# A change to a kernel

A Trainium2 kernel in raw Bass. Each change is traced through the code before it is run; then its result is given, and at the end why.

## The kernel

This version passes the check below. Parts that the changes do not touch are left out, as marked.

~~~python
from contextlib import ExitStack
import concourse.bass as bass
from concourse import mybir
F32 = mybir.dt.float32
F32R = mybir.dt.float32r
ACT = mybir.ActivationFunctionType
ALU = mybir.AluOpType
AX = mybir.AxisListType
P = 128
EPS = 1e-5
TOP_EPS = 1e-6
WINDOW = 128
MASKED = 1e30
# ... lines 14 to 30 stand in the diff
    BATCHES, TOK, D = x.shape
    EX = router.shape[0]
    HEADS = 16
    HD = D // HEADS
    C = D // P
    NG = BATCHES // PAIR
    PLACES = 4
    ROWS = PLACES * HD
    UNITS = HEADS // 2
    FUNITS = PAIR * EX // 2
    TOK2 = PAIR * TOK
# ... lines 42 to 46 left out
    def active(i, stage):
        return not isinstance(i, int) or 0 <= i - stage < NG
    STAGE_OF = {n: stage for n, stage, _ in BANK_USERS}
    BANK_OF = {n: k for n, _, k in BANK_USERS}
    def nth(i, name):
        return i - STAGE_OF[name] + 1
    def bank_of(name):
        return BANK_OF[name]
    def freed(i, name):
        g = i - STAGE_OF[name]
        unit = int(name[1:]) if name[1:].isdigit() else 0
        if name in emptied:
            return emptied[name], g + 1
        if name == "attended":
            return o2_divided, g + 1
        if name == "logits":
# ... lines 63 to 69 left out
        return (first_summed, second_scaled)[unit % 2], EX * g + 2 * (unit // 2 + 1)
    def freed_before(i, name):
        at = [n for n, _, _ in BANK_USERS].index(name)
        if not isinstance(i, int):
            back = next(k for k in range(1, len(BANK_USERS) + 1) if BANK_USERS[at - k][2] == BANK_OF[name])
            return freed(i if back <= at else i - 1, BANK_USERS[at - back][0])
        before = [(k, p) for k in range(i + 1) for p, (_, stage, to) in enumerate(BANK_USERS)
                  if (k, p) < (i, at) and to == BANK_OF[name] and active(k, stage)]
        return freed(before[-1][0], BANK_USERS[before[-1][1]][0]) if before else (r_exped, 0)
    def wait(eng, sem, value):
        if not isinstance(value, int) or value > 0:
            eng.wait_ge(sem, value)
    def wait_alone(eng, sem, value):
        if not isinstance(value, int) or value > 0:
# ... lines 84 to 86 left out
    with stack:
# ... lines 88 to 93 left out
        names = ["q1", "k1", "v1", "o1", "q2", "k2", "v2", "o2"]
        w_dram = dict(zip(names, [wq1, wk1, wv1, wo1, wq2, wk2, wv2, wo2]))
        w_scale = {n: {"q1": SCALE1, "k1": SCALE1, "q2": SCALE2, "k2": -1.0}.get(n, 1.0) for n in names}
        W = {n: sb(f"w_{n}", [P, 2, C, D], F32R) for n in names[:7]}
        W["o2"] = sb("w_o2", [P, 2, PAIR, C, D], F32R)
        WE = sb("w_experts", [P, 2, C, EX * D], F32R)
        router_t = sb("router_t", [P, 2, C, EX], F32R)
        b_dram = {"q1": bq1, "k1": bk1, "q2": bq2, "k2": bk2}
# ... lines 102 to 105 left out
        R_AT = {"v1": 0, "o1": 1, "v2": 2, "o2": 3}
# ... lines 107 to 109 left out
        falling = sb("falling", [P, PAIR, EX])
# ... lines 111 to 121 left out
        v1 = sb("v1", [P, PAIR, D])
        v2_flat = sb("v2", [P, PAIR * HEADS * 2 * HD])
        v2_by_head = v2_flat[:].rearrange("p (b e k) -> p b e k", b=PAIR, e=HEADS)
        o1 = sb("o1", [P, PAIR, D])
        o2 = sb("o2", [P, PAIR, D])
# ... lines 127 to 148 left out
        r_exp = sb("r_exp", [P, PAIR, EX])
        r_sum = sb("r_sum", [P, PAIR])
        r_rsum = sb("r_rsum", [P, PAIR])
        r_p = sb("r_p", [P, PAIR, EX])
        r_rest = sb("r_rest", [P, PAIR, EX])
        r_eq = sb("r_eq", [P, PAIR, EX])
        r_key = sb("r_key", [P, PAIR, EX])
        r_first = sb("r_first", [P, PAIR])
        r_hot = [sb(f"r_hot{j}", [P, PAIR, EX]) for j in range(2)]
# ... lines 158 to 162 left out
        r_wh = [r_eq, sb("r_wh1", [P, PAIR, EX])]
        r_c = sb("r_c", [P, PAIR, EX])
# ... lines 165 to 168 left out
        w_raw.update({"k2": x1[:], "v2": x1_o2[:]})
        o2_raw = [h[2][:], x2[:]]
        router_raw = o1[0:EX, 0, :]
# ... lines 172 to 181 left out
        attended = bank[:, BANK_OF["attended"], :]
        logits = bank[:, BANK_OF["logits"], 0:PAIR * EX].rearrange("p (b e) -> p b e", b=PAIR)
        router_ps = small[:, 128:128 + C * EX].rearrange("p (c e) -> p c e", c=C)
# ... lines 185 to 193 left out
        turned_names = ["turn_ctx", "turn_h1", "turn_o1", "turn_h2", "turn_h3"]
        filled = {n: sem(f"filled_{n}") for n in turned_names + ["turn_r"] + names}
        rounded = {n: sem(f"rounded_{n}") for n in turned_names + list(b_dram)}
        emptied = {n: sem(f"emptied_{n}") for n in turned_names + names}
# ... lines 198 to 212 left out
        emptied["turn_r"] = r_turned
        o2_high, o2_split = sem("o2_high"), sem("o2_split")
        logits_ready, r_maxed, r_exped = sem("logits_ready"), sem("r_maxed"), sem("r_exped")
        r_step, r_tail, routed, bias_routed = sem("r_step"), sem("r_tail"), sem("routed"), sem("bias_routed")
        expert_ready, base_ready, first_summed, second_scaled, second_summed = (
            sem("expert_ready"), sem("base_ready"), sem("first_summed"), sem("second_scaled"), sem("second_summed"))
        passed = {e: sem(f"passed_{n}") for n, e in (("sp", nc.sync.engine), ("pool", nc.gpsimd.engine), ("dve", nc.vector.engine))}
        block = stack.enter_context(nc.Block())
        def e_half(part, k):
            return WE[:, part, k // 2, k % 2 * EX * D // 2:(k % 2 + 1) * EX * D // 2]
# ... lines 223 to 231 left out
        def w_source(n):
            if n == "o2":
# ... lines 234 to 237 left out
        def w_out(n, part):
            if n == "o2":
# ... lines 240 to 253 left out
        def _(sp):
            with nc.allow_non_contiguous_dma("biases by channel, once"):
# ... lines 256 to 262 left out
                for n, b in (("v1", bv1), ("o1", bo1), ("v2", bv2), ("o2", bo2)):
# ... lines 264 to 272 left out
            for k in range(2 * C):
                c, some = k // 2, slice(k % 2 * EX // 2, (k % 2 + 1) * EX // 2)
# ... lines 275 to 282 left out
            def lay_heads(i, g, n, split, target, freed, count=UNITS):
                wait_alone(sp, rounded[n], nth(i, n))
# ... lines 285 to 288 left out
                wait_alone(sp, emptied[n], nth(i, n))
# ... lines 290 to 292 left out
            def iteration(i):
                gp, gs, gc, gr, ge = i - PROJECT, i - SELF, i - CROSS, i - ROUTE, i - EXPERTS
                def lay_k2():
                    if active(i, CROSS):
                        lay_heads(i, gc, "k2", k_split, ks2, cross_scored)
                def lay_q2():
                    if active(i, CROSS):
                        lay_heads(i, gc, "q2", q_split, qs2, cross_scored)
                def lay_k1():
                    if active(i, PROJECT):
                        lay_heads(i, gp, "k1", k_split, ks1_in, k1_laid, 1)
                def lay_q1():
                    if active(i, PROJECT):
                        lay_heads(i, gp, "q1", q_split, qs1, self_scored)
                def load_context():
                    if active(i, SELF):
                        if active(i, CROSS):
                            wait_alone(sp, filled["turn_ctx"], nth(i, "turn_ctx"))
# ... lines 311 to 316 left out
                def spread_w():
                    if active(i, SELF):
# ... lines 319 to 325 left out
                def store():
                    if active(i, EXPERTS):
                        wait_alone(sp, first_summed, EX * (ge + 1))
                        wait_alone(sp, second_summed, EX * (ge + 1))
                        sp.dma_start(out_g[ge], y).then_inc(stored, 16)
# ... lines 331 to 346 left out
        def _(pool):
# ... lines 348 to 357 left out
            for e in range(EX):
                nc.gpsimd.memset(falling[:, :, e:e + 1], float(EX - e)).then_inc(falling_ready, 1)
            nc.gpsimd.memset(minus_half[:], -0.5).then_inc(falling_ready, 1)
            pool.wait_ge(falling_ready, EX + 1)
# ... lines 362 to 375 left out
            def iteration(i):
                gp, gs, gc, gr, ge = i - PROJECT, i - SELF, i - CROSS, i - ROUTE, i - EXPERTS
                def deviation3():
                    if active(i, ROUTE):
# ... lines 380 to 383 left out
                def deviation2():
                    if active(i, SELF):
                        invert_deviation(1, gs)
                def residual2():
                    if active(i, CROSS):
                        pool.wait_ge(x1_ready, gc + 1)
                        wait(pool, x2_ready, gc)
                        add_bias(x1_o2, x1, "o2").then_inc(x1_o2_ready, 1)
                def residual1():
                    if active(i, PROJECT):
                        if isinstance(i, int) and i == PROJECT:
                            pool.wait_ge(bias_in, 4 * 16)
                        pool.wait_ge(x_loaded, 16 * (gp + 1))
                        wait(pool, x1_ready, gp)
                        add_bias(x_o1, x_in, "o1").then_inc(x_o1_ready, 1)
                def sum_second():
                    if not active(i, EXPERTS):
                        return
                    pool.wait_ge(base_ready, ge + 1)
                    for e in range(EX):
                        pool.wait_ge(second_scaled, EX * ge + e + 1)
                        if e:
                            pool.wait_ge(second_summed, EX * ge + e)
                        nc.gpsimd.tensor_tensor(y[:, 1, :], y[:, 1, :], scaled[:, e % 4, :], ALU.add)\
                            .then_inc(second_summed, 1)
                def clear_v2():
                    if isinstance(i, int) and i == PROJECT:
                        pool.wait_ge(w_low, 8 + 2 * C)
                        nc.gpsimd.memset(v2_flat[:], 0.0).then_inc(zeros_ready, 1)
                def clear_operands():
                    if isinstance(i, int) and i == PROJECT:
                        for s in (ks1_in[:].bitcast(F32), qs1[:].bitcast(F32), qs2[:].bitcast(F32), ks2[:].bitcast(F32), rsum1[:]):
                            nc.gpsimd.memset(s, 0.0).then_inc(zeros_ready, 1)
                def normalize1():
                    if active(i, PROJECT):
                        if active(i, CROSS):
                            wait_alone(pool, filled["turn_h2"], nth(i, "turn_h2"))
                        elif active(i - 1, PROJECT):
                            wait_alone(pool, filled["turn_h1"], nth(i - 1, "turn_h1"))
                        normalize(0, gp, x_in)
                def normalize2():
                    if active(i, SELF):
                        if active(i, PROJECT):
                            wait_alone(pool, filled["turn_h1"], nth(i, "turn_h1"))
                        elif active(i, CROSS):
                            wait_alone(pool, filled["turn_h2"], nth(i, "turn_h2"))
                        normalize(1, gs, x1)
                def normalize3():
                    if active(i, ROUTE):
                        normalize(2, gr, x2)
                def lay_k1():
                    if active(i, PROJECT):
                        wait_alone(pool, laid["k1"], MOVES * 16 * (gp + 1))
# ... lines 437 to 439 left out
                def route_weights():
                    if active(i, ROUTE):
# ... lines 442 to 444 left out
                def route_spread():
                    if active(i, ROUTE):
                        pool.wait_ge(r_tail, 4 * gr + 1)
                        nc.gpsimd.tensor_tensor(r_pw[:], r_top[:], r_w[:], ALU.mult).then_inc(r_tail, 1)
                        for j in range(2):
                            nc.gpsimd.tensor_tensor(r_wh[j][:], r_hot[j][:], r_w[:, :, j:j + 1].to_broadcast([P, PAIR, EX]), ALU.mult)\
                                .then_inc(r_tail, 1)
                def route_sum():
                    if active(i, ROUTE):
                        wait_alone(pool, first_summed, EX * gr)
                        wait_alone(pool, second_scaled, EX * gr)
                        pool.wait_ge(r_tail, 4 * gr + 4)
                        nc.gpsimd.tensor_tensor(r_c[:], r_wh[0][:], r_wh[1][:], ALU.add).then_inc(routed, 1)
                        nc.gpsimd.tensor_tensor(r_bias[:], r_pw[:, :, 0], r_pw[:, :, 1], ALU.add).then_inc(bias_routed, 1)
                def base():
                    if active(i, ROUTE):
# ... lines 461 to 464 left out
                        last.then_inc(base_ready, 1)
                def weigh_v():
                    if active(i, SELF):
                        pool.wait_ge(w_spread, 4 * 16 * (gs + 1))
                        if active(i - 1, SELF) and not (isinstance(i, int) and gs == 0):
                            pool.wait_ge(filled["turn_o1"], nth(i - 1, "turn_o1"))
                        nc.gpsimd.tensor_tensor(
                            o1[:].rearrange("p b (g x) -> p (b g) x", x=HD),
                            v1[:].rearrange("p b (g x) -> p (b g) x", x=HD),
# ... lines 474 to 494 left out
        def _(act):
# ... lines 496 to 502 left out
            def high(i, name, target):
                act.wait_ge(filled[name], nth(i, name))
                nc.scalar.activation(target[:, 0].rearrange("p c t -> p (c t)"), bank[:, bank_of(name), :], ACT.Copy)\
                    .then_inc(rounded[name], 1)
            def high_biased(i, name, target):
                if isinstance(i, int) and i == PROJECT:
                    act.wait_ge(bcol_ready, 4)
                act.wait_ge(filled[name], nth(i, name))
# ... lines 511 to 527 left out
            def iteration(i):
                gp, gs, gc, gr, ge = i - PROJECT, i - SELF, i - CROSS, i - ROUTE, i - EXPERTS
                def split_later():
                    if isinstance(i, int) and i == PROJECT:
# ... lines 532 to 536 left out
                def self_exps(u):
                    if active(i, SELF):
                        if isinstance(i, int) and i == SELF and u == 0:
                            act.wait_ge(w_low, 8)
                        wait(act, self_weighed, slot_freed(gs, u))
# ... lines 542 to 544 left out
                def cross_exps(u):
                    if active(i, CROSS):
                        if isinstance(i, int) and i == CROSS and u == 0:
                            act.wait_ge(w_low, 8 + 2 * C)
                        wait(act, cross_turned, slot_freed(gc, u))
                        exps(cross_maxed, cross_exped, gc, u, nmax2, e2, sum2_place, -1.0,
                             bank[:, bank_of(f"c{u}"), :])
                def spread_r():
                    if active(i, CROSS):
                        act.wait_ge(cross_inverted, gc + 1)
                        wait(act, o2_split, gc)
                        nc.scalar.activation(o2[:].rearrange("p b (g x) -> p (b g) x", x=HD),
                                             rsum2[:].rearrange("p b g -> p (b g)").unsqueeze(2)
                                             .to_broadcast([P, PAIR * HEADS, HD]), ACT.Copy).then_inc(r_spread, 1)
                def copy_r():
                    if active(i, CROSS):
                        act.wait_ge(filled["turn_r"], nth(i, "turn_r"))
                        nc.scalar.activation(o2[:].rearrange("p b n -> p (b n)"), bank[:, bank_of("turn_r"), :], ACT.Copy)\
                            .then_inc(r_turned, 1)
                def copy_turned(u):
                    if active(i, CROSS):
                        act.wait_ge(cross_turned, UNITS * gc + u + 1)
                        wait(act, cross_attended, UNITS * gc + u - 1)
# ... lines 568 to 580 stand in the diff
                def router_exps():
                    if active(i, ROUTE):
                        act.wait_ge(r_maxed, gr + 1)
                        for b in range(PAIR):
                            last = nc.scalar.activation(r_exp[:, b, :], logits[:, b, :], ACT.Exp, bias=r_nmax[:, b:b + 1],
                                                        accum_out=r_sum[:, b:b + 1])
                        last.then_inc(r_exped, 1)
                def high_o2():
                    if active(i, ROUTE):
                        act.wait_ge(o2_divided, gr + 1)
                        if active(i - 1, SELF):
                            act.wait_ge(filled["o1"], nth(i - 1, "o1"))
                        nc.scalar.activation(turned_o[:, 0].rearrange("p c t -> p (c t)"),
                                             o2[:].rearrange("p b n -> p (b n)"), ACT.Copy).then_inc(o2_high, 1)
                def high_ctx():
                    if active(i, CROSS):
                        high(i, "turn_ctx", turned_in)
                def high_h2():
                    if active(i, CROSS):
                        high(i, "turn_h2", turned_h)
                def high_k2():
                    if active(i, CROSS):
                        wait(act, laid["k1"], MOVES * 16 * (min(i, NG) if isinstance(i, int) else i))
                        high_biased(i, "k2", k_split)
                def high_q2():
                    if active(i, CROSS):
                        wait(act, laid["q1"], MOVES * 16 * (min(i, NG) if isinstance(i, int) else i))
                        high_biased(i, "q2", q_split)
                def high_h3():
                    if active(i, ROUTE):
                        wait(act, expert_ready, FUNITS * gr)
                        high(i, "turn_h3", turned_h3)
                def high_h1():
                    if active(i, PROJECT):
                        high(i, "turn_h1", turned_in)
                def high_q1():
                    if active(i, PROJECT):
                        if active(i, CROSS):
                            act.wait_ge(laid["q2"], MOVES * 16 * (gc + 1))
                        else:
                            wait(act, laid["q1"], MOVES * 16 * gp)
                        high_biased(i, "q1", q_split)
                def high_k1():
                    if active(i, PROJECT):
                        if active(i, CROSS):
                            act.wait_ge(laid["k2"], MOVES * 16 * (gc + 1))
                        else:
                            wait(act, laid["k1"], MOVES * 16 * gp)
                        high_biased(i, "k1", k_split)
                def high_o1():
# ... lines 631 to 637 stand in the diff
                self_exps(1)
                high_k2()
                scale_second(1)
                self_exps(2)
                high_q2()
                scale_second(2)
                self_exps(3)
                self_exps(4)
                self_exps(5)
                high_h3()
                high_h1()
                scale_second(3)
                self_exps(6)
                router_exps()
                self_exps(7)
                high_k1()
                high_q1()
                split_later()
                cross_exps(0)
                cross_exps(1)
                copy_turned(0)
                cross_exps(2)
                cross_exps(3)
                copy_turned(2)
                cross_exps(4)
                high_o1()
                cross_exps(5)
                copy_turned(4)
                cross_exps(6)
                cross_exps(7)
# ... lines 668 to 673 stand in the diff
            def split_low(some):
                for n in some:
                    dve.wait_ge(w_high, names.index(n) + 1)
                    for to, source, high_part in zip(w_out(n, 1), w_source(n), w_out(n, 0)):
                        last = nc.vector.scalar_tensor_tensor(out=to, in0=source, scalar=w_scale[n], in1=high_part,
                                                              op0=ALU.mult, op1=ALU.subtract)
                    last.then_inc(w_low, 1)
            def low(i, name, target):
                dve.wait_ge(rounded[name], nth(i, name))
                nc.vector.tensor_tensor(target[:, 1].rearrange("p c t -> p (c t)"), bank[:, bank_of(name), :],
                                        target[:, 0].rearrange("p c t -> p (c t)"), ALU.subtract)\
                    .then_inc(emptied[name], 1)
            def low_biased(i, name, target):
                dve.wait_ge(rounded[name], nth(i, name))
# ... lines 688 to 691 left out
                last.then_inc(emptied[name], 1)
# ... lines 693 to 708 left out
            def with_bias(i, name, to, done):
                dve.wait_ge(filled[name], nth(i, name))
                wait(dve, *done)
                nc.vector.tensor_tensor(to[:], in_bank(name),
                                        brow[:, R_AT[name], :].unsqueeze(1).to_broadcast([P, PAIR, D]), ALU.add)\
                    .then_inc(emptied[name], 1)
            def iteration(i):
                gp, gs, gc, gr, ge = i - PROJECT, i - SELF, i - CROSS, i - ROUTE, i - EXPERTS
                def split_first():
                    if isinstance(i, int) and i == PROJECT:
                        split_low(names[:FIRST_WEIGHTS])
                def split_later():
                    if isinstance(i, int) and i == PROJECT:
# ... lines 722 to 727 left out
                        dve.wait_ge(falling_ready, EX)
# ... lines 729 to 733 left out
                def self_max(u):
                    if active(i, SELF):
                        maxima(self_scored, self_maxed, gs, u, nmax1, bank[:, bank_of(f"s{u}"), :])
                def self_invert(u):
                    if active(i, SELF):
# ... lines 739 to 742 left out
                    if active(i, CROSS):
                        wait_alone(dve, cross_scored, UNITS * gc + u + 1)
                        for s in range(4):
                            block = bank[:, bank_of(f"c{u}"), s * P:(s + 1) * P]
                            last = nc.vector.tensor_tensor_reduce(block, block, mask[:], 1.0, MASKED, ALU.add, ALU.min,
                                                                  nmax2[:, u, s:s + 1])
                        last.then_inc(cross_maxed, 1)
                def copy_turned(u):
                    if active(i, CROSS):
                        dve.wait_ge(cross_turned, UNITS * gc + u + 1)
                        wait(dve, cross_attended, UNITS * gc + u - 1)
# ... lines 754 to 767 stand in the diff
                STEPS = 15
                def stepped(n):
                    dve.wait_ge(r_step, STEPS * gr + n)
                def wide(a, n):
                    return a.unsqueeze(2).to_broadcast([P, PAIR, n])
                def router_max():
                    if active(i, ROUTE):
                        dve.wait_ge(logits_ready, gr + 1)
                        nc.vector.tensor_reduce(r_nmax[:], logits, AX.X, ALU.max, negate=True).then_inc(r_maxed, 1)
                def route_total():
                    if active(i, ROUTE):
                        dve.wait_ge(r_exped, gr + 1)
                        nc.vector.reciprocal(r_rsum[:], r_sum[:]).then_inc(r_step, 1)
                def route_share():
                    if active(i, ROUTE):
                        stepped(1)
                        nc.vector.tensor_tensor(r_p[:], r_exp[:], wide(r_rsum[:], EX), ALU.mult).then_inc(r_step, 1)
                def route_top(j):
                    if active(i, ROUTE):
                        stepped(2 + 6 * j)
                        if j == 0:
                            wait(dve, routed, gr)
                        nc.vector.tensor_reduce(r_top[:, :, j], (r_p, r_rest)[j][:], AX.X, ALU.max).then_inc(r_step, 1)
                def route_equal(j):
                    if active(i, ROUTE):
                        stepped(3 + 6 * j)
                        nc.vector.tensor_tensor(r_eq[:], (r_p, r_rest)[j][:], wide(r_top[:, :, j], EX), ALU.is_equal)\
                            .then_inc(r_step, 1)
                def route_key(j):
                    if active(i, ROUTE):
                        stepped(4 + 6 * j)
                        nc.vector.tensor_tensor(r_key[:], r_eq[:], falling[:], ALU.mult).then_inc(r_step, 1)
                def route_place(j):
                    if active(i, ROUTE):
                        stepped(5 + 6 * j)
                        nc.vector.tensor_reduce(r_first[:], r_key[:], AX.X, ALU.max).then_inc(r_step, 1)
                def route_hot(j):
                    if active(i, ROUTE):
                        stepped(6 + 6 * j)
                        nc.vector.tensor_tensor(r_hot[j][:], falling[:], wide(r_first[:], EX), ALU.is_equal).then_inc(r_step, 1)
                def route_rest():
                    if active(i, ROUTE):
# ... lines 810 to 812 left out
                def route_norm():
                    if active(i, ROUTE):
# ... lines 815 to 817 left out
                def route_invert():
                    if active(i, ROUTE):
                        stepped(14)
                        nc.vector.reciprocal(r_rnorm[:], r_norm[:]).then_inc(r_step, 1)
                def low_o2():
                    if active(i, ROUTE):
                        dve.wait_ge(o2_high, gr + 1)
                        nc.vector.tensor_tensor(turned_o[:, 1].rearrange("p c t -> p (c t)"),
                                                o2[:].rearrange("p b n -> p (b n)"),
                                                turned_o[:, 0].rearrange("p c t -> p (c t)"), ALU.subtract)\
                            .then_inc(o2_split, 1)
                def low_ctx():
                    if active(i, CROSS):
                        low(i, "turn_ctx", turned_in)
                def low_h2():
                    if active(i, CROSS):
                        low(i, "turn_h2", turned_h)
                def add_x2():
                    if active(i, ROUTE):
                        dve.wait_ge(filled["o2"], nth(i, "o2"))
                        dve.wait_ge(x1_o2_ready, gr + 1)
                        wait(dve, base_ready, gr)
                        nc.vector.tensor_tensor(x2[:], in_bank("o2"), x1_o2[:], ALU.add).then_inc(emptied["o2"], 1)
                def statistics_x2():
                    if active(i, ROUTE):
                        dve.wait_ge(emptied["o2"], nth(i, "o2"))
                        statistics(2, x2, x2_ready)
                def aggregate_x2():
                    if active(i, ROUTE):
                        aggregate(2, gr, x2_ready)
                def low_k2():
                    if active(i, CROSS):
                        low_biased(i, "k2", k_split)
                def low_q2():
                    if active(i, CROSS):
                        low_biased(i, "q2", q_split)
                def add_v2():
                    if active(i, CROSS):
                        if isinstance(i, int) and i == CROSS:
                            dve.wait_ge(zeros_ready, 6)
                        dve.wait_ge(filled["v2"], nth(i, "v2"))
                        wait(dve, cross_attended, UNITS * gc)
                        for b in range(PAIR):
                            at = b * HEADS * 2 * HD
                            last = nc.vector.tensor_tensor(
                                v2_flat[:, at:at + HEADS * 2 * HD].rearrange("p (m k x) -> p m k x", k=4, x=HD)[:, :, 0:4:3],
                                in_bank("v2")[:, b].rearrange("p (m k x) -> p m k x", k=2, x=HD),
                                brow[:, R_AT["v2"], :].rearrange("p (m k x) -> p m k x", k=2, x=HD), ALU.add)
                        last.then_inc(emptied["v2"], 1)
                def low_h3():
                    if active(i, ROUTE):
                        low(i, "turn_h3", turned_h3)
# ... lines 870 to 876 left out
                def scale_biases():
                    if isinstance(i, int) and i == PROJECT:
# ... lines 879 to 883 left out
                def copy_w_row():
                    if active(i, SELF):
                        dve.wait_ge(self_weighed, UNITS * (gs + 1))
                        wait(dve, w_spread, 4 * 16 * gs)
                        nc.vector.tensor_copy(w_row[:], w_sum.rearrange("p (g t) -> p t g", t=8)).then_inc(w_laid, 1)
                def low_h1():
                    if active(i, PROJECT):
                        low(i, "turn_h1", turned_in)
                def low_q1():
                    if active(i, PROJECT):
                        low_biased(i, "q1", q_split)
                def low_k1():
                    if active(i, PROJECT):
                        low_biased(i, "k1", k_split)
                def low_o1():
                    if active(i, SELF):
                        low(i, "turn_o1", turned_o)
                def add_v1():
                    if active(i, PROJECT):
                        if isinstance(i, int) and i == PROJECT:
                            dve.wait_ge(bias_in, 4 * 16)
                        with_bias(i, "v1", v1, (o1_ready, gp))
                def add_x1():
                    if active(i, SELF):
                        dve.wait_ge(filled["o1"], nth(i, "o1"))
                        dve.wait_ge(x_o1_ready, gs + 1)
                        wait(dve, x1_o2_ready, gs)
                        wait(dve, ln_done[1], gs)
                        nc.vector.tensor_tensor(x1[:], in_bank("o1"), x_o1[:], ALU.add).then_inc(emptied["o1"], 1)
                def statistics_x1():
                    if active(i, SELF):
                        dve.wait_ge(emptied["o1"], nth(i, "o1"))
                        statistics(1, x1, x1_ready)
                def aggregate_x1():
                    if active(i, SELF):
                        aggregate(1, gs, x1_ready)
                def invert_r():
                    if active(i, CROSS):
                        dve.wait_ge(cross_exped, UNITS * (gc + 1))
                        wait(dve, r_spread, gc)
                        nc.vector.reciprocal(rsum2[:], sum2[:]).then_inc(cross_inverted, 1)
                def divide_o2():
                    if active(i, CROSS):
                        wait_alone(dve, cross_attended, UNITS * (gc + 1))
# ... lines 928 to 934 stand in the diff
                low_o2()
                statistics1()
                low_h2()
                sum_first(1)
                self_max(2)
                self_invert(0)
                add_x2()
                aggregate1()
                statistics_x2()
                aggregate_x2()
                sum_first(2)
                low_k2()
                self_invert(1)
                self_max(3)
                low_q2()
                self_invert(2)
                self_max(4)
                self_max(5)
                sum_first(3)
# ... lines 954 to 991 left out
                copy_turned(5)
                add_x1()
                statistics_x1()
                invert_r()
                aggregate_x1()
                route_key(1)
                route_place(1)
                copy_turned(7)
                route_hot(1)
                route_norm()
# ... lines 1002 to 1007 stand in the diff
            pe.wait_ge(ident_ready, 1)
            PRODUCTS = ((0, 0), (0, 1), (1, 0))
            def turn(i, name, source):
                wait(pe, *freed_before(i, name))
                for c in range(C):
                    for b in range(PAIR):
                        last = nc.tensor.transpose(bank[:, bank_of(name), (c * PAIR + b) * P:(c * PAIR + b + 1) * P],
                                                   source[:, b, c * P:(c + 1) * P], ident[:])
                last.then_inc(filled[name], 1)
            def project_turned(i, name, weights, turned, m):
                if m == 0:
                    wait(pe, *freed_before(i, name))
# ... lines 1020 to 1026 left out
            def project(i, name, weights, turned, b):
                if b == 0:
                    wait(pe, *freed_before(i, name))
# ... lines 1030 to 1037 left out
            def iteration(i):
                gp, gs, gc, gr, ge = i - PROJECT, i - SELF, i - CROSS, i - ROUTE, i - EXPERTS
                def turn_router():
                    if isinstance(i, int) and i == PROJECT:
                        pe.wait_ge(router_in, 16)
                        for c in range(C):
                            last = nc.tensor.transpose(router_ps[:, c, :], router_raw[:, c * P:(c + 1) * P],
                                                       ident[0:EX, 0:EX])
                        last.then_inc(router_turned, 1)
                def self_scores(u):
                    if not active(i, SELF):
                        return
                    if u == 0:
                        pe.wait_ge(laid["q1"], MOVES * 16 * (gs + 1))
                        pe.wait_ge(k1_laid, gs + 1)
                    wait(pe, *freed_before(i, f"s{u}"))
# ... lines 1054 to 1059 left out
                def self_weights(u):
                    if not active(i, SELF):
                        return
                    if isinstance(i, int) and i == SELF and u == 0:
# ... lines 1064 to 1066 left out
                    if u == 0:
                        wait(pe, w_laid, gs)
# ... lines 1069 to 1075 left out
                def cross_scores(u):
                    if not active(i, CROSS):
                        return
                    if u == 0:
                        pe.wait_ge(laid["q2"], MOVES * 16 * (gc + 1))
                        pe.wait_ge(laid["k2"], MOVES * 16 * (gc + 1))
                    wait(pe, *freed_before(i, f"c{u}"))
# ... lines 1083 to 1087 left out
                def cross_turn(u):
# ... lines 1089 to 1091 left out
                    wait(pe, *freed_before(i, f"t{u}"))
# ... lines 1093 to 1097 left out
                def cross_attend(u):
                    if not active(i, CROSS):
                        return
                    if u == 0:
                        pe.wait_ge(emptied["v2"], nth(i, "v2"))
                        wait(pe, *freed_before(i, "attended"))
                    pe.wait_ge(*((e2_by_dve, UNITS // 2 * gc + u // 2 + 1) if u % 2 else
                                 (e2_by_act, UNITS // 2 * gc + u // 2 + 1)))
                    for hh in range(2):
                        for b in range(PAIR):
                            e = cross_head(u, hh)
                            tile, col = o2_slot(e, b) // 2 * 2 * HD, (e // 8 * PAIR + b) * P
                            last = nc.tensor.matmul(attended[tile:tile + 2 * HD, col:col + P], v2_by_head[:, b, e, :],
                                                    e2_t[:, u % 2, hh, b, :], start=(u % 2 == 0), stop=(u % 2 == 1))
                    last.then_inc(cross_attended, 1)
                def turn_r():
                    if active(i, CROSS):
                        pe.wait_ge(r_spread, gc + 1)
                        turn(i, "turn_r", o2)
                def route():
                    if not active(i, ROUTE):
                        return
                    pe.wait_ge(emptied["turn_h3"], nth(i, "turn_h3"))
                    wait(pe, *freed_before(i, "logits"))
                    for b in range(PAIR):
                        for k, (wp, xp) in enumerate(PRODUCTS):
                            for c in range(C):
                                last = nc.tensor.matmul(logits[:, b, :], turned_h3[:, xp, c, b * TOK:(b + 1) * TOK],
                                                        router_t[:, wp, c, :], start=(k == 0 and c == 0),
# ... lines 1127 to 1138 stand in the diff
                    terms = [(wp, xp, c) for wp, xp in PRODUCTS for c in range(C)]
                    for k in range(len(terms) // 2 * (h % 2), len(terms) // 2 * (h % 2 + 1)):
                        wp, xp, c = terms[k]
                        last = nc.tensor.matmul(bank[:, bank_of(f"f{f}"), :],
                                                turned_h3[:, xp, c, b * TOK:(b + 1) * TOK], WE[:, wp, c, col:col + 2 * D],
                                                start=(k == 0), stop=(k == len(terms) - 1))
                    if not first_half:
                        last.then_inc(expert_ready, 1)
                def turn_ctx():
                    if active(i, CROSS):
                        pe.wait_ge(c_loaded, 16 * (gc + 1))
                        turn(i, "turn_ctx", c_in)
                def turn_h2():
                    if active(i, CROSS):
                        pe.wait_ge(ln_done[1], gc + 1)
                        turn(i, "turn_h2", h[1])
                def turn_h3():
                    if active(i, ROUTE):
                        pe.wait_ge(ln_done[2], gr + 1)
                        turn(i, "turn_h3", h[2])
                def turn_h1():
                    if active(i, PROJECT):
                        pe.wait_ge(ln_done[0], gp + 1)
                        turn(i, "turn_h1", h[0])
                def turn_o1():
                    if active(i, SELF):
                        pe.wait_ge(o1_ready, gs + 1)
                        turn(i, "turn_o1", o1)
                def project_out2(part):
                    if active(i, ROUTE):
                        pe.wait_ge(o2_split, gr + 1)
                        project(i, "o2", W["o2"], turned_o, part)
                def project_k2(part):
                    if active(i, CROSS):
                        pe.wait_ge(emptied["turn_ctx"], nth(i, "turn_ctx"))
                        project_turned(i, "k2", W["k2"], turned_in, part)
                def project_v2(part):
                    if active(i, CROSS):
                        pe.wait_ge(emptied["turn_ctx"], nth(i, "turn_ctx"))
                        project(i, "v2", W["v2"], turned_in, part)
                def project_q2(part):
                    if active(i, CROSS):
                        pe.wait_ge(emptied["turn_h2"], nth(i, "turn_h2"))
                        project_turned(i, "q2", W["q2"], turned_h, part)
                def project_q1(part):
                    if active(i, PROJECT):
                        pe.wait_ge(emptied["turn_h1"], nth(i, "turn_h1"))
                        project_turned(i, "q1", W["q1"], turned_in, part)
                def project_k1(part):
                    if active(i, PROJECT):
                        if isinstance(i, int) and i == PROJECT and part == 0:
                            pe.wait_ge(w_low, FIRST_WEIGHTS)
                        pe.wait_ge(emptied["turn_h1"], nth(i, "turn_h1"))
                        project_turned(i, "k1", W["k1"], turned_in, part)
                def project_v1(part):
                    if active(i, PROJECT):
                        pe.wait_ge(emptied["turn_h1"], nth(i, "turn_h1"))
                        project(i, "v1", W["v1"], turned_in, part)
                def project_out1(part):
# ... lines 1198 to 1220 stand in the diff
                project_q2(0)
                project_q2(1)
                experts_half(10)
                self_scores(4)
                experts_half(11)
                self_weights(0)
                self_weights(1)
                self_weights(2)
                self_scores(5)
                experts_half(12)
                experts_half(13)
                project_v2(0)
                turn_h3()
                experts_half(14)
                project_v2(1)
                experts_half(15)
                turn_h1()
# ... lines 1238 to 1241 left out
                route()
                project_k1(0)
                cross_scores(0)
                project_k1(1)
                cross_scores(1)
                project_q1(0)
                project_q1(1)
                cross_scores(2)
                self_weights(5)
                self_weights(6)
                self_weights(7)
# ... lines 1253 to 1260 stand in the diff
                cross_turn(2)
# ... lines 1262 to 1272 stand in the diff
                project_out1(1)
                cross_turn(6)
                cross_attend(4)
                cross_attend(5)
                cross_turn(7)
                cross_attend(6)
                turn_r()
                cross_attend(7)
            pipeline(pe, iteration)
_INS = ["x", "ctx_1024"] + [f"L0_{a}_{w}" for a in ("attn", "xattn")
                            for w in ("Wq", "bq", "Wk", "bk", "Wv", "bv", "Wo", "bo")] \
    + ["L0_ffn_router_w", "L0_ffn_expert_weights"]
def kernel(**inputs):
    import numpy as _np
    import concourse.bacc as _bacc
    from concourse import mybir as _mybir
    from concourse.bass_utils import run_bass_kernel_spmd as _run
    nc = _bacc.Bacc("TRN2", target_bir_lowering=False, num_devices=1)
    arrays, args = {}, []
    for name in _INS:
        a = _np.ascontiguousarray(inputs[name])
        arrays[f"in_{name}"] = a
# ... lines 1295 to 1300 left out
~~~

## The check

Each version is built for the chip and then run in the instruction-level simulator with its race detector on. The run must end, and the outputs must be finite and agree with the reference within bounds. A version can fail by a data race, a semaphore race, a deadlock, NaN or inf, wrong values, a read of memory that it has not written, or a refusal by the build. The simulator fills memory that was never written with NaN and refuses most reads of bytes that still belong to an earlier tile. The race detector takes semaphore waits and drains, with what follows from them, as order. Queue order serves between TensorE's matmuls and transposes, except in the row-tile case below; on another engine it does not order a compute instruction's write after an earlier compute instruction's read, whatever the distance. It also counts as data races, when nothing orders them, two engines on one PSUM bank and 32-partition quadrant, reads included; two matmuls from different row tiles of one tiling mode into one bank and quadrant; and two Pool instructions in which different Q7 cores both read or both write the same 16 partitions, the cores being counted from each operand's start partition. A wait on an engine's compute instruction covers its earlier compute instructions. Most reads of SBUF or PSUM bytes last written under another tensor's name are refused, padding included.

## Change 1, to the kernel above

~~~diff
--- before.py
+++ after.py
@@ -14,17 +14,18 @@
 PAIR = 2
 PROJECT, SELF, CROSS, ROUTE, EXPERTS = range(5)
 STAGES = 5
+EARLY_UNITS, EARLY_SUMS = 4, 1
 BANK_USERS = [
-    ("f0", EXPERTS, 4), ("f1", EXPERTS, 5), ("turn_ctx", CROSS, 6), ("s0", SELF, 3), ("f2", EXPERTS, 1),
-    ("s1", SELF, 2), ("f3", EXPERTS, 0), ("turn_h2", CROSS, 5), ("s2", SELF, 4), ("k2", CROSS, 6),
-    ("o2", ROUTE, 3), ("f4", EXPERTS, 2), ("s3", SELF, 1), ("q2", CROSS, 3), ("f5", EXPERTS, 5),
-    ("s4", SELF, 2), ("s5", SELF, 3), ("f6", EXPERTS, 0), ("v2", CROSS, 4), ("turn_h3", ROUTE, 1),
-    ("f7", EXPERTS, 6), ("turn_h1", PROJECT, 0), ("s6", SELF, 4), ("s7", SELF, 5), ("logits", ROUTE, 3),
-    ("k1", PROJECT, 6), ("c0", CROSS, 1), ("c1", CROSS, 2), ("q1", PROJECT, 0), ("c2", CROSS, 4),
-    ("t0", CROSS, 1), ("c3", CROSS, 3), ("c4", CROSS, 5), ("t1", CROSS, 6), ("v1", PROJECT, 2),
-    ("c5", CROSS, 0), ("attended", CROSS, 1), ("t2", CROSS, 4), ("c6", CROSS, 3), ("turn_o1", SELF, 6),
-    ("t3", CROSS, 2), ("c7", CROSS, 5), ("t4", CROSS, 4), ("o1", SELF, 6), ("t5", CROSS, 4), ("t6", CROSS, 2),
-    ("t7", CROSS, 3), ("turn_r", CROSS, 6),
+    ("turn_ctx", CROSS, 2), ("s0", SELF, 3), ("s1", SELF, 4), ("turn_h2", CROSS, 0), ("s2", SELF, 3),
+    ("k2", CROSS, 2), ("o2", ROUTE, 1), ("f4", EXPERTS, 5), ("s3", SELF, 4), ("q2", CROSS, 0),
+    ("f5", EXPERTS, 6), ("s4", SELF, 3), ("s5", SELF, 4), ("f6", EXPERTS, 5), ("v2", CROSS, 1),
+    ("turn_h3", ROUTE, 2), ("f7", EXPERTS, 6), ("turn_h1", PROJECT, 0), ("s6", SELF, 3), ("s7", SELF, 4),
+    ("logits", ROUTE, 6), ("k1", PROJECT, 1), ("c0", CROSS, 3), ("c1", CROSS, 4), ("q1", PROJECT, 2),
+    ("c2", CROSS, 3), ("t0", CROSS, 5), ("c3", CROSS, 4), ("f0", ROUTE, 5), ("c4", CROSS, 3), ("t1", CROSS, 5),
+    ("f1", ROUTE, 6), ("v1", PROJECT, 0), ("c5", CROSS, 4), ("attended", CROSS, 6), ("t2", CROSS, 5),
+    ("c6", CROSS, 3), ("f2", ROUTE, 5), ("turn_o1", SELF, 2), ("t3", CROSS, 5), ("c7", CROSS, 4),
+    ("t4", CROSS, 5), ("f3", ROUTE, 6), ("o1", SELF, 0), ("t5", CROSS, 5), ("t6", CROSS, 5), ("t7", CROSS, 5),
+    ("turn_r", CROSS, 1),
 ]
 def decoder_layer(nc, x, ctx, wq1, bq1, wk1, bk1, wv1, bv1, wo1, bo1,
                   wq2, bq2, wk2, bk2, wv2, bv2, wo2, bo2, router, experts, out):
@@ -568,13 +569,15 @@
                         nc.scalar.activation(e2_t[:, 0].rearrange("p h b a -> p (h b a)"), bank[:, bank_of(f"t{u}"), :], ACT.Copy)\
                             .then_inc(e2_by_act, 1)
                 def scale_second(q):
-                    if not active(i, EXPERTS):
+                    stage = ROUTE if q < EARLY_SUMS else EXPERTS
+                    if not active(i, stage):
                         return
-                    act.wait_ge(expert_ready, FUNITS * ge + 2 * q + 2)
+                    g = i - stage
+                    act.wait_ge(expert_ready, FUNITS * g + 2 * q + 2)
                     if q == 0:
-                        act.wait_ge(routed, ge + 1)
+                        act.wait_ge(routed, g + 1)
                     for e in (2 * q, 2 * q + 1):
-                        wait(act, second_summed, EX * ge + max(e - 3, 0))
+                        wait(act, second_summed, EX * g + max(e - 3, 0))
                         nc.scalar.activation(scaled[:, e % 4, :], bank[:, bank_of(f"f{2 * q + 1}"), (e % 2) * D:(e % 2 + 1) * D],
                                              ACT.Copy,
                                              scale=r_c[:, 1, e:e + 1]).then_inc(second_scaled, 1)
@@ -631,7 +634,6 @@
                     if active(i, SELF):
                         high(i, "turn_o1", turned_o)
                 high_ctx()
-                scale_second(0)
                 high_o2()
                 self_exps(0)
                 high_h2()
@@ -668,6 +670,7 @@
                 copy_turned(6)
                 spread_r()
                 copy_r()
+                scale_second(0)
             pipeline(act, iteration)
         @block.vector
         def _(dve):
@@ -754,14 +757,16 @@
                         nc.vector.tensor_copy(e2_t[:, 1].rearrange("p h b a -> p (h b a)"), bank[:, bank_of(f"t{u}"), :])\
                             .then_inc(e2_by_dve, 1)
                 def sum_first(q):
-                    if not active(i, EXPERTS):
+                    stage = ROUTE if q < EARLY_SUMS else EXPERTS
+                    if not active(i, stage):
                         return
-                    dve.wait_ge(expert_ready, FUNITS * ge + 2 * q + 1)
+                    g = i - stage
+                    dve.wait_ge(expert_ready, FUNITS * g + 2 * q + 1)
                     for e in (2 * q, 2 * q + 1):
                         if e == 0:
-                            dve.wait_ge(base_ready, ge + 1)
+                            dve.wait_ge(base_ready, g + 1)
                         else:
-                            dve.wait_ge(first_summed, EX * ge + e)
+                            dve.wait_ge(first_summed, EX * g + e)
                         nc.vector.scalar_tensor_tensor(
                             out=y[:, 0, :], in0=bank[:, bank_of(f"f{2 * q}"), (e % 2) * D:(e % 2 + 1) * D], scalar=r_c[:, 0, e:e + 1],
                             in1=y[:, 0, :], op0=ALU.mult, op1=ALU.add).then_inc(first_summed, 1)
@@ -928,7 +933,6 @@
                         dve.wait_ge(r_turned, gc + 1)
                         nc.vector.tensor_tensor(o2[:].rearrange("p b n -> p (b n)"), attended,
                                                 o2[:].rearrange("p b n -> p (b n)"), ALU.mult).then_inc(o2_divided, 1)
-                sum_first(0)
                 self_max(0)
                 low_ctx()
                 self_max(1)
@@ -1002,6 +1006,7 @@
                 route_invert()
                 split_later()
                 divide_o2()
+                sum_first(0)
             pipeline(dve, iteration)
         @block.tensor
         def _(pe):
@@ -1127,12 +1132,14 @@
                                                         stop=(k == 2 and c == C - 1))
                     last.then_inc(logits_ready, 1)
                 def experts_half(h):
-                    if not active(i, EXPERTS):
+                    f = h // 2
+                    if not active(i, STAGE_OF[f"f{f}"]):
                         return
-                    f = h // 2
                     first_half = h % 2 == 0
                     if first_half:
-                        if isinstance(i, int) and i == EXPERTS and f == 0:
+                        if f == 0:
+                            pe.wait_ge(emptied["turn_h3"], nth(i, "f0"))
+                        if isinstance(i, int) and i == STAGE_OF["f0"] and f == 0:
                             pe.wait_ge(w_low, 8 + 2 * C)
                         wait(pe, *freed_before(i, f"f{f}"))
                     b, col = f % PAIR, (f // PAIR) * 2 * D
@@ -1198,23 +1205,15 @@
                     if active(i, SELF):
                         pe.wait_ge(emptied["turn_o1"], nth(i, "turn_o1"))
                         project(i, "o1", W["o1"], turned_o, part)
-                experts_half(0)
-                experts_half(1)
-                experts_half(2)
                 turn_ctx()
-                experts_half(3)
                 self_scores(0)
-                experts_half(4)
                 self_scores(1)
-                experts_half(5)
-                experts_half(6)
                 turn_h2()
                 self_scores(2)
                 project_k2(0)
                 project_k2(1)
                 project_out2(0)
                 project_out2(1)
-                experts_half(7)
                 experts_half(8)
                 self_scores(3)
                 experts_half(9)
@@ -1253,8 +1252,12 @@
                 turn_router()
                 cross_turn(0)
                 cross_scores(3)
+                experts_half(0)
+                experts_half(1)
                 cross_scores(4)
                 cross_turn(1)
+                experts_half(2)
+                experts_half(3)
                 project_v1(0)
                 cross_scores(5)
                 cross_attend(0)
@@ -1262,11 +1265,15 @@
                 project_v1(1)
                 cross_attend(1)
                 cross_scores(6)
+                experts_half(4)
+                experts_half(5)
                 turn_o1()
                 cross_turn(3)
                 cross_attend(2)
                 cross_scores(7)
                 cross_turn(4)
+                experts_half(6)
+                experts_half(7)
                 cross_attend(3)
                 project_out1(0)
                 cross_turn(5)
~~~

### Trace

1. The diff, hunk by hunk.
 - Constants and `BANK_USERS`: adds `EARLY_UNITS, EARLY_SUMS = 4, 1`. It re-plans banks 0 to 6, and f0 to f3 move from stage EXPERTS to ROUTE, late in the iteration.
 - ACT `scale_second`: for q=0 the stage becomes ROUTE. It touches `expert_ready`, `routed`, `second_summed`, `second_scaled`.
 - ACT order: `scale_second(0)` leaves the head, and stands last, after `copy_r()`.
 - DVE `sum_first`: same stage choice. It touches `expert_ready`, `base_ready`, `first_summed`.
 - DVE order: `sum_first(0)` leaves the head, and stands last, after `divide_o2()`.
 - PE `experts_half`: active by `STAGE_OF`, with a new wait on `emptied["turn_h3"]`.
 - PE order: halves 0 to 7 leave the head and stand among the cross units.

2. Group numbering. `expert_ready` gains one per unit, eight per group if `FUNITS` is 8. The f0 to f3 of group g are made at i = g+3, and f4 to f7 at i = g+4, before the next group's f0. So unit f of group g brings the count to `FUNITS*g + f + 1`. `sum_first(0)` at ROUTE waits for `FUNITS*g + 1`, and `sum_first(1)` at EXPERTS waits for `FUNITS*g + 3`. Both agree with the producer's numbering.

3. The new wait in `experts_half`. For f=0, `nth(i, "f0")` = i - 3 + 1. `turn_h3` is also at ROUTE, so `nth(i, "turn_h3")` is the same number. At i=3 it is 1. It is met by DVE `low_h3` of iteration 3. The source `turned_h3` is therefore complete, and that wait is sound.

4. Reuse of `turned_h3`. Halves 8 to 15 of group g read it at i = g+4. `high_h3` has `wait(act, expert_ready, FUNITS * gr)`, which at i=4 asks for all eight units of group 0. PE issues `turn_h3()` after half 13, and half 15 follows without waiting for `high_h3`. This closes.

5. Warm-up and the new bank plan.
 - At i=0, `turn_h1` bank 0, `k1` bank 1, `q1` bank 2, `v1` bank 0. `v1` waits for `emptied["turn_h1"]`, which DVE gives without needing `v1`.
 - At i=1, s2 takes bank 3 after s0. ACT runs `self_exps(0)` before `high_h2`, so s0 can be released while PE stands at s2.
 - At i=2, c2 takes bank 3 after c0. ACT's `cross_exps(0)` stands before anything that needs c2.
 The slot rules in `slot_freed` are left out, so full proof of the warm-up is not available. Nothing printed stops it.

6. Question: at i=3, can t1 get its bank? The table holds `("t0", CROSS, 5)`, `("f0", ROUTE, 5)`, `("t1", CROSS, 5)`. Between f0 and t1 only c4 stands, in bank 3. With i=3, f0 is active as group 0, and t1 is active as group 1 provided NG is at least 2. `freed_before(3, "t1")` picks the last earlier bank 5 user, which is f0 of iteration 3. `freed(3, "f0")` has g=0 and unit=0. The printed last return gives `(first_summed, second_scaled)[0]`, value `EX*0 + 2*(0 + 1)` = 2. PE executes `wait(pe, *freed_before(i, f"t{u}"))`, so it stands at `cross_turn(1)` until `first_summed >= 2`.
 For a symbolic i the search backwards from t1 finds the same f0 with `back <= at`, giving `EX*(i-3) + 2`.

7. Who raises `first_summed`? Only `sum_first` on DVE. At i=3, `sum_first(1)`, `(2)` and `(3)` are inactive, since EXPERTS starts at i=4. The two increments must come from `sum_first(0)`, which is now DVE's last call in the iteration. DVE's program has in front of it `copy_turned(5)`, `copy_turned(7)` and `divide_o2()`.
 `copy_turned(5)` has `dve.wait_ge(cross_turned, UNITS * gc + u + 1)` = 8*1+6 = 14. After iteration 2 the count is 8, and t0 makes it 9. The tenth needs t1 itself, where PE is held. `divide_o2` further waits for `cross_attended` to reach 16, and every `cross_attend` stands after `cross_turn(1)` in PE's program.
 So PE waits at t1 for DVE's `sum_first(0)`, and DVE waits for turns that PE has yet to issue. The ring has no way out, since each engine works through its own instruction stream and a `wait_ge` holds it.

8. Could a left-out line release it? Another engine would have to raise `first_summed`. Pool and SP only wait on it (`route_sum`, `store`). Lines 63 to 69 of `freed` are left out, but they stand under `if name == "logits":` and before the return that indexes by `unit % 2`; that return's formula fits only the f units. The DVE calls of the ring in step 7, `copy_turned(5)`, `copy_turned(7)`, `divide_o2()` and `sum_first(0)`, are printed after the hidden span. The ring rests on printed lines.

9. Question: does f1 fare better? `("f1", ROUTE, 6)` is followed in bank 6 by `("attended", CROSS, 6)`. `cross_attend(0)` would wait for `second_scaled >= EX*(i-3) + 2`. Its source, `scale_second(0)`, stands last on ACT after `copy_turned(6)`, `spread_r()` and `copy_r()`. `copy_r` waits for `filled["turn_r"]`, issued on PE after `cross_attend(6)`. This is a second ring of the same kind.

10. f2 and f3. `("f2", ROUTE, 5)` is followed by `("t3", CROSS, 5)`, so t3 at i=3 would need `first_summed >= 4`. That comes from `sum_first(1)`, which runs only at i=4. `f3` in bank 6 is next used within the following iteration by f5, and `scale_second(1)` stands near ACT's head there, so f3 closes. t3 would be a third ring, across iterations.

11. Does another failure arrive sooner? PSUM reuse is guarded by `freed_before`, and the stop is caused by that guard, so f0's bytes are not overwritten in a race. `r_c` is read only in `sum_first` and `scale_second`, neither of which runs before the stop. `EARLY_UNITS` is unused in the printed lines, which is harmless to the build. The operands and their shapes are unchanged, so legality is unaffected.

12. Weighing. The first fault met is the ring at t1 in iteration 3, certain on every schedule once CROSS and ROUTE overlap. The rings at `attended` and t3 stand behind it. It would be absent only with a single pair group, NG = 1; the batch count is not printed, yet the pipeline with a symbolic i is built for several. The forecast is a deadlock.

Verdict before the run: it deadlocks (chance of passing: 3 in 100).

### Result

The version deadlocked.

~~~text
DeadlockException: Deadlock detected!
simulate(): machine quiescent with 32 timeline(s) still parked — deadlock:
  core 0 I-1534: parked on SemWait { wait: SyncWait { sync_type: semaphore, id: 188, ant_name: Some("cross_turned"), wait_mode: sem_ge_imm, wait_value: Some(11), wait_reg: None }, receive_overhead_ns: 4 }
  core 0 I-265: parked on SemWait { wait: SyncWait { sync_type: semaphore, id: 181, ant_name: Some("x_o1_ready"), wait_mode: sem_ge_imm, wait_value: Some(4), wait_reg: None }, receive_overhead_ns: 0 }
  core 0 I-2695: parked on SemWait { wait: SyncWait { sync_type: semaphore, id: 188, ant_name: Some("cross_turned"), wait_mode: sem_ge_imm, wait_value: Some(10), wait_reg: None }, receive_overhead_ns: 11 }
  core 0 I-4500: parked on SemWait { wait: SyncWait { sync_type: semaphore, id: 206, ant_name: Some("first_summed"), wait_mode: sem_ge_imm, wait_value: Some(2), wait_reg: None }, receive_overhead_ns: 29 }
[cut]
~~~

## Trying a fix

Steps 6, 7, 9 and 10 hold: `first_summed` at 2 is PE's wait for `t1`, `cross_turned` at 10 is DVE's `copy_turned(1)`. The repair tried here is to hold f0 and f1 through the cross units, and issue f1 to f3 where banks permit.

~~~diff
--- before.py
+++ after.py
@@ -22,9 +22,9 @@
     ("turn_h3", ROUTE, 2), ("f7", EXPERTS, 6), ("turn_h1", PROJECT, 0), ("s6", SELF, 3), ("s7", SELF, 4),
     ("logits", ROUTE, 6), ("k1", PROJECT, 1), ("c0", CROSS, 3), ("c1", CROSS, 4), ("q1", PROJECT, 2),
-    ("c2", CROSS, 3), ("t0", CROSS, 5), ("c3", CROSS, 4), ("f0", ROUTE, 5), ("c4", CROSS, 3), ("t1", CROSS, 5),
-    ("f1", ROUTE, 6), ("v1", PROJECT, 0), ("c5", CROSS, 4), ("attended", CROSS, 6), ("t2", CROSS, 5),
-    ("c6", CROSS, 3), ("f2", ROUTE, 5), ("turn_o1", SELF, 2), ("t3", CROSS, 5), ("c7", CROSS, 4),
-    ("t4", CROSS, 5), ("f3", ROUTE, 6), ("o1", SELF, 0), ("t5", CROSS, 5), ("t6", CROSS, 5), ("t7", CROSS, 5),
-    ("turn_r", CROSS, 1),
+    ("c2", CROSS, 3), ("t0", CROSS, 5), ("c3", CROSS, 4), ("f0", ROUTE, 0), ("c4", CROSS, 3), ("t1", CROSS, 5),
+    ("v1", PROJECT, 2), ("c5", CROSS, 4), ("attended", CROSS, 1), ("t2", CROSS, 5),
+    ("c6", CROSS, 3), ("turn_o1", SELF, 6), ("t3", CROSS, 5), ("f1", ROUTE, 2), ("c7", CROSS, 4),
+    ("t4", CROSS, 5), ("o1", SELF, 6), ("t5", CROSS, 5), ("t6", CROSS, 5), ("t7", CROSS, 5),
+    ("turn_r", CROSS, 6), ("f2", ROUTE, 5), ("f3", ROUTE, 6),
 ]
 def decoder_layer(nc, x, ctx, wq1, bq1, wk1, bk1, wv1, bv1, wo1, bo1,
@@ -1257,6 +1257,4 @@
                 cross_scores(4)
                 cross_turn(1)
-                experts_half(2)
-                experts_half(3)
                 project_v1(0)
                 cross_scores(5)
@@ -1266,13 +1264,11 @@
                 cross_attend(1)
                 cross_scores(6)
-                experts_half(4)
-                experts_half(5)
                 turn_o1()
                 cross_turn(3)
+                experts_half(2)
+                experts_half(3)
                 cross_attend(2)
                 cross_scores(7)
                 cross_turn(4)
-                experts_half(6)
-                experts_half(7)
                 cross_attend(3)
                 project_out1(0)
@@ -1286,4 +1282,8 @@
                 turn_r()
                 cross_attend(7)
+                experts_half(4)
+                experts_half(5)
+                experts_half(6)
+                experts_half(7)
             pipeline(pe, iteration)
 _INS = ["x", "ctx_1024"] + [f"L0_{a}_{w}" for a in ("attn", "xattn")
~~~

f0, f1 and `attended` now keep banks 0, 2 and 1 until the next iteration, and every turn stays in bank 5. f2 and f3 follow `cross_attend(7)`; f4 and f5 take their banks after `sum_first(1)` and `scale_second(1)`. Unit order, and so `expert_ready`, is unchanged. The risk lies in left-out calls: where `add_v1` and `low_q1` stand, and whether the early sums meet a race that the deadlock hid. Chance of passing: 77 in 100.

The patched version passed the check.

The run confirms that the patched version ends and keeps its results in the simulator; it was not run on a chip. The patch cures the rings. It keeps f0 and f1 among the cross units, f1 now after `cross_turn(3)`, and it issues f2 and f3 only after the last cross unit. The run shows one repair that works, not that a repair must take this form. Two corrections: step 10's "so f3 closes" is false, and "every turn" covers only t0 to t7, since `turn_o1` and `turn_r` use bank 6. Giving the 10 to `copy_turned(1)` guesses at a left-out call.

## Why change 1 failed

The deciding rule comes from the code: bank owners follow table order, and each engine runs its own stream. A release must not lie behind work that the waiting engine issues later. Before the change, PE issued f0 to f3 ahead of its cross scores, turns and attends, and `sum_first(0)` and `scale_second(0)` stood near the heads of DVE and ACT, ahead of the copies of the turned units. After it, PE waits at t1 for `first_summed` to reach 2, while `sum_first(0)` stands on DVE behind copies of turns that PE has yet to issue. A chip would hang too, as the Trainium skill's page on debugging hangs lists unsatisfiable semaphore waits as a cause (not run).

The trace in hindsight. The forecast was right. Steps 6 and 7 decided it, and the message confirms the wait for 2.
Step 10 is false in "so f3 closes". It looked only at who follows f3. Before f3, bank 6 belongs to `attended`, so f3 at i = 3 needs `o2_divided` >= 2. `divide_o2` needs `cross_attended` 16, while `cross_attend(3)` to `cross_attend(7)` stand after `experts_half(7)` on PE. That is another ring.
The patched version has none of the rings at t1, `attended`, t3 or f3.
Step 7 used `copy_turned(5)` and its 14. DVE likely stopped earlier, at 10, in a call that is left out. The warm-up doubt of step 5 is settled up to iteration 3, and the run shows CROSS and ROUTE do overlap.

To carry over. When a PSUM bank's users, or the calls that release them, are moved, check for each user both the previous owner and the next one: the release must come from a call that its engine reaches without needing work the waiting engine issues later.
